# A change to a kernel

A Trainium2 kernel in raw Bass for eight cores. Each change is traced through the code before it is run; then its result is given, and at the end why.

## The inputs

From the reference program:

~~~python
kernel_name = 'mk_xattn_seq_d1_seqx_r4_fb2be4'
~~~

The reference program's inputs, by name, type and shape, before any split over the cores:

~~~text
x: float32 [64, 256, 320]
ctx_2048: float32 [64, 120, 512]
L0_xattn_to_q_w: float32 [320, 320]
L0_xattn_to_k_w: float32 [512, 320]
L0_xattn_to_v_w: float32 [512, 320]
L0_xattn_to_k_object_w: float32 [512, 320]
L0_xattn_to_v_object_w: float32 [512, 320]
L0_xattn_to_k_others_w: float32 [512, 320]
L0_xattn_to_v_others_w: float32 [512, 320]
L0_xattn_to_k_ip_w: float32 [512, 320]
L0_xattn_to_v_ip_w: float32 [512, 320]
L0_xattn_to_out_w: float32 [320, 320]
L0_xattn_to_out_b: float32 [320]
~~~

## The kernel

This version passes the check below. Parts that the changes do not touch are left out, as marked.

~~~python
import concourse.bass as bass
from concourse import mybir
from contextlib import ExitStack
F32 = mybir.dt.float32
F32R = mybir.dt.float32r
BF16 = mybir.dt.bfloat16
ALU = mybir.AluOpType
ACT = mybir.ActivationFunctionType
AX = mybir.AxisListType
NCORES = 8
ALL, S, C = 64, 256, 320
B = ALL // NCORES
CTX, NKEY = 512, 120
HEADS, HD = 20, 16
SEG = [(0, 77), (77, 4), (81, 4), (85, 35)]
NSEG = len(SEG)
SCALE = HD ** -0.5
P = 128
G = 5
NC = 3
SLOTS = 8 * NC
PARTS = 3
QPART = [0, 0, 0, 1, 1, 2]
KPART = [0, 1, 2, 0, 1, 0]
KEY_ROWS = ((0, 1, 2), (3, 4, 5))
NROW = HD * len(QPART)
SHIFT = PARTS * NSEG
PAIRS = HEADS // 2
KC = CTX // P
TXT, IPS = B * SEG[0][1], B * SEG[3][1]
SMALL = B * SEG[1][1]
HALF = B // 2
SMALLS = -1
KTILES = [(c, 0, HALF, 0) for c in range(NC)] + [(c, 0, B, 3) for c in range(NC)] + [(0, 0, B, SMALLS)] + [(c, HALF, HALF, 0) for c in range(NC)]
NKT = len(KTILES)
KT_SMALL = KTILES.index((0, 0, B, SMALLS))
KFIRST = KT_SMALL + 1
KBANK = (0, 1, 2, 3, 0, 1, 2, 3, 2, 3)
def k_bank_before(t):
    return max((u for u in range(t) if KBANK[u] == KBANK[t]), default=-1)
def tiles_of(first, count):
    return [(at, min(first + count - at, P)) for at in range(first, first + count, P)]
VTILES = [(0, *t) for t in tiles_of(0, TXT)] + [(3, *t) for t in tiles_of(0, IPS)] + [(SMALLS, 0, 2 * SMALL)]
NVT = len(VTILES)
VB, NV = 2, 3
TOK_A, TOK_B, WK_TXT, WQ, TOK_IP, WK_IP, WK_OBJ, WK_OTH, WV_IP, WV_TXT, WV_OBJ, WV_OTH, WO = range(13)
SPLITS = (WK_TXT, TOK_A, TOK_IP, WK_IP, WQ, TOK_B, WV_TXT, WV_IP, WO)
LATE_SPLITS = SPLITS[7:]
def split_number(item):
    return SPLITS.index(item) + 1
LOADS = (-374, -11, 218, 348, 429, 605, 868, 977)
INPUTS = (-151, 24, 340, 553, 732, 906, 1073, 1255)
QUERIES = (141, 262, 438, 610, 794, 992, 1168, 1342)
KEYS = (155, 176, 348, 551, 727, 926, 1099, 1268)
MAXIMUMS = (244, 416, 593, 778, 973, 1145, 1318, 1502)
SOFTMAX = (490, 673, 851, 1046, 1204, 1375, 1558, 1738)
SUMS = (703, 867, 1065, 1229, 1399, 1590, 1751, 1946)
WEIGHTS = (905, 1079, 1248, 1435, 1615, 1781, 1958, 2124)
OUTPUTS = (1246, 1510, 1635, 1809, 2002, 2116, 2323, 2681)
RESIDUALS = (594, 1035, 1453, 1605, 1726, 1903, 2047, 2156)
def at(origin, *steps):
    return tuple(tuple(t + step for t in origin) for step in steps)
X_LOAD = at(LOADS, 0)
X_AT = at(INPUTS, 0)
X_LOW = at(INPUTS, 26)
Q_AT = at(QUERIES, 0, 27, 43)
Q_HIGH = at(QUERIES, 17, 37, 69)
Q_LEFT = at(QUERIES, 11, 54, 87)
Q_MID = at(QUERIES, 58, 81, 87)
Q_LOW = at(QUERIES, 89, 96, 103)
Q_LOAD = at(QUERIES, -29, -26, -17)
K_LOAD = at(KEYS, 0, 18)
MAX_AT = at(MAXIMUMS, 0, 26, 54, 75, 93)
MAXIMA = at(MAXIMUMS, 35, 64, 78, 111, 113)
MAX_HIGH = at(MAXIMUMS, 137)
MAX_LEFT = at(MAXIMUMS, 142)
MAX_MID = at(MAXIMUMS, 147)
MAX_LOW = at(MAXIMUMS, 150)
MT_AT = at(MAXIMUMS, 162)
MT_COPY = at(MAXIMUMS, 178)
M_LOAD = at(MAXIMUMS, 111)
SCORES = at(SOFTMAX, 0, 11, 45, 46, 70, 85, 98, 115, 138, 144)
EXPS = at(SOFTMAX, 19, 41, 68, 70, 90, 92, 109, 130, 150, 169)
DENS = at(SUMS, 0)
DEN_COPY = at(SUMS, 31)
INVERT = at(SUMS, 75)
INV_HIGH = at(SUMS, 82)
INV_LEFT = at(SUMS, 73)
INV_MID = at(SUMS, 117)
INV_LOW = at(SUMS, 101)
INV_STACK = at(SUMS, 20, 46, 59)
NORMS = at(WEIGHTS, 0, 6, 33, 53, 67, 76, 109, 116, 129, 135)
NORMALISE = at(WEIGHTS, 35, 58, 71, 83, 103, 111, 134, 138, 176, 179)
V_LOAD = at(WEIGHTS, -223)
V_FILL = at(WEIGHTS, -68)
ATTENDS = at(WEIGHTS, 119, 187, 223)
T_COPY = at(WEIGHTS, 128, 209, 260)
T_LOW = at(WEIGHTS, 154, 213, 244)
BIAS_AT = at(OUTPUTS, -58)
O_AT = at(OUTPUTS, 0, 51)
FINISH = at(OUTPUTS, 35, 85)
OUT_STORE = at(OUTPUTS, 4)
RES_LOAD = at(RESIDUALS, 0)
WO_LOAD = -2857
SPLIT_AT = (315, 350)
K_AT = (-1087, -344, -73)
KEY_HIGH = (-1194, 141, 334)
KEY_REST = (-1190, 145, 338)
KEY_MID = (-833, 238, 490)
KEY_LOW = (-829, 242, 494)
V_AT = (-948, -493, -438, -152, 311, 329, 344, 353, 550)
V_PAD = (-1213, -833, -537, 5, 351, 358, 401, 443, 554)
V_STORE = (-580, -316, -25, 216, 362, 408, 500, 589, 604)
BEGIN, END = -2877, 2806
CHUNKS = ((0, 8), (8, 16), (16, HEADS))
def due(times, now):
    for x, row in enumerate(times):
        for b in range(B):
            if row[b] == now:
                yield b, x
def once(times, now):
    return [x for x, t in enumerate(times) if t == now]
def turns(**times):
    order = sorted((row[b], name, b, x) for name, step in times.items() for b in range(B) for x, row in enumerate(step))
    order = [(name, b, x) for _, name, b, x in order]
    return dict(zip(order[1:], order))
def slot(n):
    g, j = divmod(n, 4)
    return 3 * (4 * (g % 2) + j) + g // 2
def cross_attention(nc, source, out):
    x_t, k_shift = source["x_t"], source["k_shift"]
    v_rows = {s: nc.dram_tensor(f"v_rows{s}", [B, n, C], F32, kind="Internal").ap() for s, n in ((0, SEG[0][1]), (SMALLS, 2 * SEG[1][1]), (3, SEG[3][1]))}
    ctx = ExitStack()
    with ctx:
        def sb(name, shape, dt):
            return ctx.enter_context(nc.sbuf_tensor(name, shape, dt))
        def split_in_place(stack, name, shape):
            with nc.sbuf_tensor(f"{name}_land", shape, F32) as land:
                pass
            return land, stack.enter_context(nc.sbuf_tensor(f"{name}_lo", shape, F32R))
        def ps(name, shape, dt):
            return ctx.enter_context(nc.psum_tensor(name, shape, dt))
        def sem(name):
            return ctx.enter_context(nc.semaphore(name))
        def ring(name, n):
            return [sem(f"{name}{i}") for i in range(n)]
        R, HB, PB = 3, 2, 3
        wq_hi = sb("wq_hi", [P, NC, NC * P], F32R)
        wq_land, wq_lo = split_in_place(ctx, "wq", [P, NC, NC * P])
        wo_hi = sb("wo_hi", [P, NC, C], F32R)
        wo_land, wo_lo = split_in_place(ctx, "wo", [P, NC, C])
        bias_sb = sb("bias_sb", [P, C], F32)
        den_sb = sb("den_sb", [NKEY, G, 32], F32)
        bcast_sb = sb("bcast_sb", [NROW, 8, NKEY], BF16)
        ident = sb("ident_sb", [P, P], BF16)
        halves = sb("halves", [P, 2], F32)
        x_sb = sb("x_sb", [P, 2, NC, S], F32)
        x_hi = sb("x_hi", [P, NC, S], F32R)
        x_lo = sb("x_lo", [P, NC - 1, S], F32R)
        q_part = sb("q_part", [P, PARTS, NC, S], BF16)
        q_rest = sb("q_rest", [P, NC, S], F32)
        q_stack = sb("q_stack", [NROW + SHIFT, R, SLOTS, S], BF16)
        k_blk = sb("k_blk", [P, PARTS, B, NC, NKEY], BF16)
        k_stack = sb("k_stack", [NROW + SHIFT, R, SLOTS, NKEY], BF16)
        m_sb = sb("m_sb", [P, R, 2, NC, NSEG, 8], F32)
        m_rest = sb("m_rest", [P, 2 * NC, NSEG * 8], F32)
        m_part = sb("m_part", [P, 2 * NC, PARTS, NSEG * 8], BF16)
        m_t = sb("m_t", [SHIFT * 8, NC, S], BF16)
        with ExitStack() as early:
            def esb(name, shape, dt):
                return early.enter_context(nc.sbuf_tensor(name, shape, dt))
            wk_hi = esb("wk_hi", [P, KC, NC * P], F32R)
            wk_land, wk_lo = split_in_place(early, "wk", [P, KC, NC * P])
            rest = esb("rest", [P, 2, 512], F32)
            small_k = esb("small_k", [2 * SMALL, NC * P], F32)
            small_order = esb("small_order", [2 * SMALL, 2 * SMALL], F32)
            esb("early_end", [P, 640], F32)
            ip_hi = esb("ip_hi", [P, KC, IPS], F32R)
            ip_land, ip_lo = split_in_place(early, "ip", [P, KC, IPS])
            txt_hi = esb("txt_hi", [P, KC, TXT], F32R)
            txt_land, txt_lo = split_in_place(early, "txt", [P, KC, TXT])
            wip_hi = esb("wip_hi", [P, KC, NC * P], F32R)
            wip_land, wip_lo = split_in_place(early, "wip", [P, KC, NC * P])
            wv_hi = esb("wv_hi", [P, KC, C], F32R)
            wv_land, wv_lo = split_in_place(early, "wv", [P, KC, C])
            obj_land = esb("obj_land", [P, KC, NC * P], F32)
            oth_land = esb("oth_land", [P, KC, NC * P], F32)
            small_tok = esb("small_tok", [P, KC, 2 * SMALL], F32)
            v_raw = esb("v_raw", [P, NV, C], F32)
        p_sb = sb("p_sb", [NKEY, PB, HEADS, S], F32)
        v_land = sb("v_land", [NKEY, C], F32)
        v_sb = sb("v_sb", [NKEY, HB, HEADS, 32], F32)
        xres = sb("xres", [P, HB, 2, C], F32)
        den = sb("den", [P, S], F32)
        inv = sb("inv", [P, S], F32)
        inv_rest = sb("inv_rest", [P, S], F32)
        inv_part = sb("inv_part", [P, PARTS, S], BF16)
        inv_stack = sb("inv_stack", [NROW, HB, 4, S], BF16)
        t_raw = sb("t_raw", [P, S], F32)
        att_hi = sb("att_hi", [P, HB, NC, S], F32R)
        att_lo = sb("att_lo", [P, HB, NC, S], F32R)
        a_ps = ps("a_ps", [P, 2, 512], F32)
        b_ps = ps("b_ps", [P, 2, 2, S], F32)
        r_ps = ps("r_ps", [P, 2, 2, S], F32)
        q_ps = ps("q_ps", [P, 512], F32)
        t_ps = ps("t_ps", [P, 512], F32)
        k_ps = [a_ps[:, 0, :], a_ps[:, 1, :]] + [b_ps[:, i, :, :].rearrange("p a q -> p (a q)") for i in range(2)]
        v_ps = [r_ps[:, i, :, :].rearrange("p a q -> p (a q)") for i in range(2)]
        consts_in = sem("consts_in")
        bias_in = sem("bias_in")
        raw_in = ring("raw_in", WO + 1)
        raw_high, raw_low, proj_low = sem("raw_high"), sem("raw_low"), sem("proj_low")
        small_in = sem("small_in")
        k_proj, k_hi, k_rest, k_mid, k_lo = (sem(n) for n in ("k_proj", "k_hi", "k_rest", "k_mid", "k_lo"))
        small_proj, small_copied = sem("small_proj"), sem("small_copied")
        v_proj, v_cast = sem("v_proj"), sem("v_cast")
        v_out = ring("v_out", NV)
        shift_in = sem("shift_in")
        zeroed = sem("zeroed")
        x_in = ring("x_in", 2)
        k_in, xres_in = ring("k_in", R), ring("xres_in", HB)
        v_in, v_clear, v_filled = sem("v_in"), sem("v_clear"), sem("v_filled")
        x_high = sem("x_high")
        x_low = sem("x_low")
        q_in, m_in = ring("q_in", R), ring("m_in", R)
        stored = ring("stored", HB)
        q_done = sem("q_done")
        q_hi, q_mid = sem("q_hi"), sem("q_mid")
# ... lines 229 to 250 left out
        biased = sem("biased")
        out_done = sem("out_done")
        block = ctx.enter_context(nc.Block())
        def raw_ready(eng, item):
            eng.wait_ge(raw_in[item], 16)
        def v_stores(i, v):
            return sum(32 if VTILES[t][0] == SMALLS else 16 for t in range(i, v, NV))
        def context_done(eng):
            eng.wait_ge(v_proj, NVT)
            for i in range(NV):
                eng.wait_ge(v_out[i], v_stores(i, NVT))
        q_turn = turns(project=Q_AT, turn=MT_AT, out=O_AT)
        t_turn = turns(sums=DENS, attend=ATTENDS)
        def mt_bank():
            return q_ps[0:SHIFT * 8, 0:NC * S // 2].bitcast(BF16).rearrange("p (c q) -> p c q", c=NC)
        def out_bank(b, half):
            return a_ps[:, half, :] if b == B - 1 else q_ps
        def norm_bank(n):
            return r_ps[0:NKEY, n % 2, :, :]
        def score_bank(n):
            return b_ps[0:NKEY, n % 2, :, :]
        def q_bank(b, c):
            return (q_ps, t_ps, r_ps[:, 0, :, :].rearrange("p a q -> p (a q)"))[c] if b == 0 else q_ps
        def run(early, step):
            early()
            for now in range(BEGIN, END):
                step(now)
        def splits(now):
            return [LATE_SPLITS[x] for x in once(SPLIT_AT, now)]
        def k_view(part, t):
            c, b0, nb, s = KTILES[t]
            if s == SMALLS:
                at, n = SEG[1]
                return k_blk[:, part, :, :, at:at + 2 * n].rearrange("p b c n -> p c b n")
            at, n = SEG[s]
            return k_blk[:, part, b0:b0 + nb, c, at:at + n]
        def k_result(t):
            c, b0, nb, s = KTILES[t]
            if s == SMALLS:
                return k_ps[KBANK[t]][:, 0:NC * 2 * SMALL].rearrange("p (c b n) -> p c b n", c=NC, b=B)
            return k_ps[KBANK[t]][:, 0:nb * SEG[s][1]].rearrange("p (b n) -> p b n", b=nb)
        def k_left(t):
            c, b0, nb, s = KTILES[t]
            if s == SMALLS:
                return rest[:, t % 2, 0:NC * 2 * SMALL].rearrange("p (c b n) -> p c b n", c=NC, b=B)
            return rest[:, t % 2, 0:nb * SEG[s][1]].rearrange("p (b n) -> p b n", b=nb)
        HALVES = {TOK_A: slice(0, TXT // 2), TOK_B: slice(TXT // 2, TXT)}
        def raw_view(item):
            if item in HALVES:
                return txt_land[:, :, HALVES[item]]
            tensor, n = {
                WQ: (wq_land, NC * P), TOK_IP: (ip_land, IPS), WK_IP: (wip_land, NC * P), WK_TXT: (wk_land, NC * P),
                WK_OBJ: (obj_land, NC * P), WK_OTH: (oth_land, NC * P), WV_IP: (wip_land, C), WV_TXT: (wv_land, C),
                WV_OBJ: (obj_land, C), WV_OTH: (oth_land, C), WO: (wo_land, C),
            }[item]
            return tensor[:, :, 0:n]
        def high_view(item):
            if item in HALVES:
                return txt_hi[:, :, HALVES[item]]
            return {
                WQ: wq_hi[:, :, :], WO: wo_hi[:, :, :], TOK_IP: ip_hi[:, :, :], WK_IP: wip_hi[:, :, :], WK_TXT: wk_hi[:, :, :],
                WV_IP: wip_hi[:, :, 0:C], WV_TXT: wv_hi[:, :, :],
            }[item]
        def low_view(item):
            if item in HALVES:
                return txt_lo[:, :, HALVES[item]]
            return {
                WQ: wq_lo[:, :, :], WO: wo_lo[:, :, :], TOK_IP: ip_lo[:, :, :], WK_IP: wip_lo[:, :, :], WK_TXT: wk_lo[:, :, :],
                WV_IP: wip_lo[:, :, 0:C], WV_TXT: wv_lo[:, :, :],
            }[item]
        A_BANKS = [((0, 0), (0, 1)), ((0, 2), (0, 3)), ((1, 0), (1, 1)), ((1, 2), (1, 3)), ((0, 4), (1, 4))]
        sources = {
            WQ: source["wq"], TOK_IP: source["ctx_ip"], WK_IP: source["wk3"], TOK_A: source["ctx_txt"][:, 0:TXT // 2],
            TOK_B: source["ctx_txt"][:, TXT // 2:TXT], WK_TXT: source["wk0"], WK_OBJ: source["wk1"], WK_OTH: source["wk2"],
            WV_IP: source["wv3"], WV_TXT: source["wv0"], WV_OBJ: source["wv1"], WV_OTH: source["wv2"], WO: source["wo"],
        }
        @block.sync
        def _(sp):
            def load_x(b):
                if b >= 2:
                    sp.wait_ge(x_low, 2 * (b - 1))
                sp.dma_start(x_sb[:, b % 2, :, :], x_t[b:b + 1, :, :, :].rearrange("o p c q -> (o p) c q")).then_inc(x_in[b % 2], 16)
            def load_raw(item):
                sp.dma_start(raw_view(item), sources[item].rearrange("(k p) n -> p k n", p=P)).then_inc(raw_in[item], 16)
            def early():
                for item in (WK_TXT, TOK_A, TOK_IP, WK_IP):
                    load_raw(item)
                load_x(0)
                load_raw(WQ)
                sp.dma_start(small_tok[:, :, :], source["ctx_small"].rearrange("(k p) n -> p k n", p=P)).then_inc(small_in, 16)
                sp.dma_start(small_order[:, :], source["small_order"]).then_inc(small_in, 16)
                for item in (WK_OBJ, WK_OTH, TOK_B, WV_TXT):
                    load_raw(item)
                for name, dst in (("ident", ident), ("e_den", den_sb), ("e_bcast", bcast_sb), ("wo_rows", halves)):
                    sp.dma_start(dst[:], source[name]).then_inc(consts_in, 16)
                load_x(1)
                for part in range(PARTS):
                    stack_queries(0, part)
                first_keys()
                load_value_weights()
                for i in range(R):
                    sp.dma_start(k_stack[NROW:, i, :, :], k_shift).then_inc(shift_in, 16)
                load_x(2)
            def load_value_weights():
                sp.wait_ge(k_proj, KT_SMALL)
                sp.wait_ge(small_proj, 1)
                for item in (WV_IP, WV_OBJ, WV_OTH):
                    load_raw(item)
            def first_keys():
                for row, part_done in ((0, k_hi), (3, k_hi), (1, k_mid), (2, k_lo)):
                    sp.wait_ge(part_done, KFIRST)
                    sp.dma_start(k_stack[row:NROW:len(KPART), 0, :, :], k_blk[:, KPART[row], 0, :, :]).then_inc(k_in[0], 16)
            def next_x(b, _):
                if b > 2:
                    load_x(b)
            def stack_keys(b, half):
                i = b % R
                if b >= R and half == 0:
                    sp.wait_ge(b_done, PAIRS * (b - R + 1))
                sp.wait_ge(k_lo, KFIRST if b < HALF else NKT)
                for row in KEY_ROWS[half]:
                    sp.dma_start(k_stack[row:NROW:len(KPART), i, :, :], k_blk[:, KPART[row], b, :, :]).then_inc(k_in[i], 16)
            def next_keys(b, half):
                if b > 0:
                    stack_keys(b, half)
            def stack_queries(b, part):
                i = b % R
                if b >= R and part == 0:
                    sp.wait_ge(b_done, PAIRS * (b - R + 1))
                sp.wait_ge((q_hi, q_mid, q_lo)[part], 3 * b + 3)
                for row in [r for r in range(len(QPART)) if QPART[r] == part]:
                    sp.dma_start(q_stack[row:NROW:len(QPART), i, :, :], q_part[:, part, :, :]).then_inc(q_in[i], 16)
            def next_queries(b, part):
                if b > 0:
                    stack_queries(b, part)
            def stack_maxima(b, _):
                i = b % R
                sp.wait_ge(mt_copied, b + 1)
                for c in range(NC):
                    sp.dma_start(q_stack[NROW:, i, c:SLOTS:NC, :], m_t[:, c, :]).then_inc(m_in[i], 16)
            def stack_inverses(b, part):
                i = b % HB
                if b >= HB and part == 0:
                    sp.wait_ge(r_done, PAIRS * (b - HB + 1))
                sp.wait_ge((i_hi, i_mid, i_lo)[part], b + 1)
                sp.dma_start(inv_stack[32 * part:32 * part + 32, i, :, :], inv_part[:, part, :]).then_inc(inv_in[i], 16)
            def load_values(b, _):
                if b == 0:
                    context_done(sp)
                else:
                    sp.wait_ge(v_filled, b)
                for s, rows in v_rows.items():
                    at, n = SEG[1][0] if s == SMALLS else SEG[s][0], rows.shape[1]
                    sp.dma_start(v_land[at:at + n, :], rows[b:b + 1, :, :].rearrange("o n d -> (o n) d")).then_inc(v_in, 16)
            def load_output_weights():
                load_raw(WO)
                sp.dma_start(bias_sb[:, :], source["bias"]).then_inc(bias_in, 16)
            def load_residual(b, _):
                i = b % HB
                if b >= HB:
                    sp.wait_ge(stored[i], 16 * (b // HB))
                sp.dma_start(xres[:, i, :, :], source["x"][b:b + 1, :, :].rearrange("o (p h) c -> (o p) h c", h=2)).then_inc(xres_in[i], 16)
            def store_result(b, _):
                i = b % HB
                sp.wait_ge(out_done, 2 * b + 2)
                sp.dma_start(out[b:b + 1, :, :].rearrange("o (p h) c -> (o p) h c", h=2), xres[:, i, :, :]).then_inc(stored[i], 16)
            def iteration(now):
                steps = [
                    (X_LOAD, next_x),
                    (INV_STACK, stack_inverses),
                    (Q_LOAD, next_queries),
                    (K_LOAD, next_keys),
                    (V_LOAD, load_values),
                    (M_LOAD, stack_maxima),
                    (RES_LOAD, load_residual),
                    (OUT_STORE, store_result),
                ]
                for times, step in steps:
                    for b, x in due(times, now):
                        step(b, x)
                if now == WO_LOAD:
                    load_output_weights()
            run(early, iteration)
            for i in range(HB):
                sp.wait_ge(stored[i], 16 * len(range(i, B, HB)))
        NCONST = 16 * 4
        @block.tensor
        def _(pe):
            def q_bank_free(name, b, x):
                before, b, x = q_turn.get((name, b, x), (None, 0, 0))
                if before == "project":
                    pe.wait_ge(q_hi, 3 * b + x + 1)
                elif before == "turn":
                    pe.wait_ge(mt_copied, b + 1)
                elif before == "out":
                    pe.wait_ge(out_done, 2 * b + x + 1)
            def t_bank_free(name, b, x):
                before, b, x = t_turn.get((name, b, x), (None, 0, 0))
                if before == "sums":
                    pe.wait_ge(d_copied, b + 1)
                elif before == "attend":
                    pe.wait_ge(t_copied, 3 * b + x + 1)
            def project_q(b, c):
                if c == 0:
                    pe.wait_ge(raw_low, split_number(WQ))
                    pe.wait_ge(x_low, 2 * b + 2)
                if b > 0:
                    q_bank_free("project", b, c)
                col = slice(c * P, (c + 1) * P)
                q = q_bank(b, c)[:, 0:S]
                for k in range(NC):
                    nc.tensor.matmul(q, wq_hi[:, k, col], x_hi[:, k, :], start=(k == 0), stop=False)
                    if k < NC - 1:
                        nc.tensor.matmul(q, wq_hi[:, k, col], x_lo[:, k, :], start=False, stop=False)
                for k in range(NC):
                    last = nc.tensor.matmul(q, wq_lo[:, k, col], x_hi[:, k, :], start=False, stop=(k == NC - 1))
                last.then_inc(q_done, 1)
            def next_q(b, c):
                if b > 0:
                    project_q(b, c)
            def scores_for_max(b, a):
                i = b % R
                if a == 0:
                    pe.wait_ge(q_in[i], 16 * len(QPART) * (b // R + 1))
                    pe.wait_ge(k_in[i], 16 * len(KPART) * (b // R + 1))
                    if b == 0:
                        pe.wait_ge(k_rest, KT_SMALL)
                if a > 0 or b > 0:
                    pe.wait_ge(max_done, 5 * b + a)
                for bank, (half, g) in enumerate(A_BANKS[a]):
                    for j in range(4):
                        at = slot(4 * g + j)
                        last = nc.tensor.matmul(a_ps[:, bank, j * NKEY:(j + 1) * NKEY],
                                                q_stack[0:NROW, i, at, half * P:(half + 1) * P],
                                                k_stack[0:NROW, i, at, :], start=True, stop=True)
                last.then_inc(a_done, 1)
            def transpose_max(b, _):
                pe.wait_ge(m_lo, b + 1)
                if b == 0:
                    pe.wait_ge(consts_in, NCONST)
                q_bank_free("turn", b, 0)
                for c in range(NC):
                    for half in range(2):
                        last = nc.tensor.transpose(mt_bank()[:, c, half * P:(half + 1) * P],
                                                   m_part[:, NC * half + c, :, :].rearrange("p a s -> p (a s)"), ident[:, :])
                last.then_inc(mt_done, 1)
            def scores(b, u):
                i, n = b % R, PAIRS * b + u
                if u == 0:
                    pe.wait_ge(shift_in, 16 * R)
                    if b == 0:
                        pe.wait_ge(k_rest, NKT)
                    pe.wait_ge(m_in[i], 48 * (b // R + 1))
                if n >= 2:
                    pe.wait_ge(exp_done, n - 1)
                for h in range(2):
                    at = slot(2 * u + h)
                    last = nc.tensor.matmul(score_bank(n)[:, h, :], k_stack[:, i, at, :], q_stack[:, i, at, :], start=True, stop=True)
                last.then_inc(b_done, 1)
            def reciprocals(b, u):
                i, n = b % HB, PAIRS * b + u
                if u == 0:
                    pe.wait_ge(inv_in[i], 16 * PARTS * (b // HB + 1))
                if n >= 2:
                    pe.wait_ge(p_done, n - 1)
                r = norm_bank(n)
                for h in range(2):
                    g, j = divmod(2 * u + h, 4)
                    last = nc.tensor.matmul(r[:, h, :], bcast_sb[:, 4 * (g // 4) + j, :], inv_stack[:, i, g % 4, :], start=True, stop=True)
                last.then_inc(r_done, 1)
            def denominators(b, _):
                pe.wait_ge(exp_done, PAIRS * (b + 1))
                t_bank_free("sums", b, 0)
                for n in range(HEADS):
                    g, j = divmod(n, 4)
                    last = nc.tensor.matmul(t_ps[32 * j:32 * j + 32, 0:S], den_sb[:, g, :], p_sb[:, b % PB, n, :],
                                            start=(g == 0), stop=(g == G - 1), tile_position=(0, 32 * j), skip_group_check=True)
                last.then_inc(d_done, 1)
            def attend(b, c):
                i = b % HB
                first, end = CHUNKS[c]
                pe.wait_ge(p_done, PAIRS * b + end // 2)
                if c == 0:
                    pe.wait_ge(v_filled, b + 1)
                t_bank_free("attend", b, c)
                for n in range(first, end):
                    g, j = divmod(n, 4)
                    last = nc.tensor.matmul(t_ps[32 * j:32 * j + 32, 0:S], v_sb[:, i, n, :], p_sb[:, b % PB, n, :],
                                            start=(g % 2 == 0), stop=(g % 2 == 1 or g == G - 1), tile_position=(0, 32 * j), skip_group_check=True)
                last.then_inc(v_done, 1)
            def project_out(b, half):
# ... lines 542 to 556 left out
            def iteration(now):
                steps = [
                    (NORMS, reciprocals),
                    (SCORES, scores),
                    (Q_AT, next_q),
                    (ATTENDS, attend),
                    (MT_AT, transpose_max),
                    (O_AT, project_out),
                    (MAX_AT, scores_for_max),
                    (DENS, denominators),
                ]
                for times, step in steps:
                    for b, x in due(times, now):
                        step(b, x)
                for x in once(K_AT, now):
                    k_tile(KFIRST + x)
                for v in once(V_AT, now):
                    v_tile(v)
            def product(out, left, right, done, lows_ready):
                terms = ((0, 0), (0, 1), (1, 0))
                for at, (x, y) in enumerate(terms):
                    if at == 1:
                        pe.wait_ge(raw_low, lows_ready)
                    for k in range(KC):
                        last = nc.tensor.matmul(out, left[x](k), right[y](k),
                                                start=(k == 0 and at == 0), stop=(k == KC - 1 and at == len(terms) - 1))
                last.then_inc(done, 1)
            def small_keys():
                pe.wait_ge(small_in, 32)
                pe.wait_ge(q_hi, 2)
                raw_ready(pe, WK_OBJ)
                raw_ready(pe, WK_OTH)
                for k in range(KC):
                    for item, row in ((WK_OBJ, 0), (WK_OTH, SMALL)):
                        last = nc.tensor.matmul(t_ps[row:row + SMALL, 0:NC * P], small_tok[:, k, row:row + SMALL], raw_view(item)[:, k, :],
                                                start=(k == 0), stop=(k == KC - 1), tile_position=(0, row), skip_group_check=True)
                last.then_inc(small_proj, 1)
# ... lines 594 to 601 left out
                    last.then_inc(k_proj, 1)
                    return
                ready = split_number(TOK_B if b0 > 0 else TOK_A if s == 0 else WK_IP)
                pe.wait_ge(raw_high, ready)
                n = SEG[s][1]
                weight = (wk_hi, wk_lo) if s == 0 else (wip_hi, wip_lo)
                src = (txt_hi, txt_lo) if s == 0 else (ip_hi, ip_lo)
                product(k_ps[KBANK[t]][:, 0:nb * n], [lambda k, x=x: x[:, k, c * P:(c + 1) * P] for x in weight],
                        [lambda k, x=x: x[:, k, b0 * n:(b0 + nb) * n] for x in src], k_proj, ready)
            def v_tile(v):
                s, at, n = VTILES[v]
                if v >= VB:
                    pe.wait_ge(v_cast, v - VB + 1)
                out = v_ps[v % VB]
                if s == SMALLS:
                    for k in range(KC):
                        for item, row in ((WV_OBJ, 0), (WV_OTH, SMALL)):
                            raw_ready(pe, item)
                            last = nc.tensor.matmul(out[row:row + SMALL, 0:C], small_tok[:, k, row:row + SMALL], raw_view(item)[:, k, :],
                                                    start=(k == 0), stop=(k == KC - 1), tile_position=(0, row), skip_group_check=True)
                    last.then_inc(v_proj, 1)
                    return
                if v == 0:
                    pe.wait_ge(q_hi, NC)
                ready = split_number(WV_TXT if s == 0 else WV_IP)
                pe.wait_ge(raw_high, ready)
                weight = (wv_hi, wv_lo) if s == 0 else (wip_hi, wip_lo)
                src = (txt_hi, txt_lo) if s == 0 else (ip_hi, ip_lo)
                product(out[0:n, 0:C], [lambda k, x=x: x[:, k, at:at + n] for x in src],
                        [lambda k, x=x: x[:, k, 0:C] for x in weight], v_proj, ready)
            def early():
                for t in range(NC + 1):
                    k_tile(t)
                for c in range(NC):
                    project_q(0, c)
                for t in range(NC + 1, KT_SMALL):
                    k_tile(t)
                small_keys()
                k_tile(KT_SMALL)
            run(early, iteration)
        @block.scalar
        def _(act):
            def first_keys():
                for row, part_done in ((5, k_hi), (4, k_mid)):
                    act.wait_ge(part_done, KFIRST)
                    act.dma_start(k_stack[row:NROW:len(KPART), 0, :, :], k_blk[:, KPART[row], 0, :, :]).then_inc(k_in[0], 16)
            def high_x(b):
                act.wait_ge(x_in[b % 2], 16 * (b // 2 + 1))
                nc.scalar.activation(x_hi[:, :, :], x_sb[:, b % 2, :, :], ACT.Copy).then_inc(x_high, 1)
            def next_x(b, _):
                if b > 0:
                    act.wait_ge(q_done, 3 * b)
                    high_x(b)
            def high_q(b, c):
                act.wait_ge(q_done, 3 * b + c + 1)
                if b > 0:
                    act.wait_ge(q_in[(b - 1) % R], 16 * len(QPART) * ((b - 1) // R + 1))
                nc.scalar.activation(q_part[:, 0, c, :], q_bank(b, c)[:, 0:S], ACT.Copy)
                nc.scalar.activation(q_rest[:, c, :], q_bank(b, c)[:, 0:S], ACT.Copy).then_inc(q_hi, 1)
            def next_high_q(b, c):
                if b > 0:
                    high_q(b, c)
            def mid_q(b, c):
                act.wait_ge(q_left, 3 * b + c + 1)
                nc.scalar.activation(q_part[:, 1, c, :], q_rest[:, c, :], ACT.Copy).then_inc(q_mid, 1)
            def next_mid_q(b, c):
                if b > 0:
                    mid_q(b, c)
            def exponentials(b, u):
                act.wait_ge(b_done, PAIRS * b + u + 1)
                if b == 0 and u == 0:
                    act.wait_ge(k_lo, NKT)
                if b == 1 and u == 0:
                    context_done(act)
                if b >= PB:
                    act.wait_ge(v_done, 3 * (b - PB) + u // 4 + 1)
                nc.scalar.activation(p_sb[:, b % PB, 2 * u:2 * u + 2, :], score_bank(PAIRS * b + u), ACT.Exp, scale=SCALE).then_inc(exp_done, 1)
            def high_max(b, _):
                act.wait_ge(max_done, 5 * b + 5)
                if b > 0:
                    act.wait_ge(mt_done, b)
                nc.scalar.activation(m_part[:, :, 0, :], m_sb[:, b % R, :, :, :, :].rearrange("p a c s h -> p (a c) (s h)"), ACT.Copy).then_inc(m_hi, 1)
            def mid_max(b, _):
                act.wait_ge(m_left, b + 1)
                nc.scalar.activation(m_part[:, :, 1, :], m_rest[:, :, :], ACT.Copy).then_inc(m_mid, 1)
            def copy_max(b, _):
                act.wait_ge(mt_done, b + 1)
                if b > 0:
                    act.wait_ge(m_in[(b - 1) % R], 48 * ((b - 1) // R + 1))
                nc.scalar.activation(m_t[:, :, :], mt_bank(), ACT.Copy).then_inc(mt_copied, 1)
            def copy_den(b, _):
                if b == 0:
                    context_done(act)
                act.wait_ge(d_done, b + 1)
                if b > 0:
                    act.wait_ge(recip_done, b)
                nc.scalar.activation(den[:, :], t_ps[:, 0:S], ACT.Copy).then_inc(d_copied, 1)
            def high_inv(b, _):
                act.wait_ge(recip_done, b + 1)
                if b > 0:
                    act.wait_ge(inv_in[(b - 1) % HB], 16 * PARTS * ((b - 1) // HB + 1))
                    act.wait_ge(i_left, b)
                nc.scalar.activation(inv_part[:, 0, :], inv[:, :], ACT.Copy).then_inc(i_hi, 1)
            def mid_inv(b, _):
                act.wait_ge(i_left, b + 1)
                nc.scalar.activation(inv_part[:, 1, :], inv_rest[:, :], ACT.Copy).then_inc(i_mid, 1)
            def copy_attention(b, c):
                i = b % HB
                act.wait_ge(v_done, 3 * b + c + 1)
                if c == 0 and b >= HB:
                    act.wait_ge(o_done, 2 * b - 2 * HB + 2)
                if c > 0 or b > 0:
                    act.wait_ge(t_low, 3 * b + c)
                nc.scalar.activation(att_hi[:, i, c, :], t_ps[:, 0:S], ACT.Copy)
                nc.scalar.activation(t_raw[:, :], t_ps[:, 0:S], ACT.Copy).then_inc(t_copied, 1)
            def iteration(now):
                steps = [
                    (EXPS, exponentials),
                    (INV_MID, mid_inv),
                    (X_AT, next_x),
                    (Q_HIGH, next_high_q),
                    (INV_HIGH, high_inv),
                    (MT_COPY, copy_max),
                    (T_COPY, copy_attention),
                    (Q_MID, next_mid_q),
                    (MAX_HIGH, high_max),
                    (DEN_COPY, copy_den),
                    (MAX_MID, mid_max),
                ]
                for times, step in steps:
                    for b, x in due(times, now):
                        step(b, x)
                for item in splits(now):
                    high_raw(item)
                for x in once(KEY_HIGH, now):
                    high_k(KFIRST + x)
                for x in once(KEY_MID, now):
                    mid_k(KFIRST + x)
                for v in once(V_STORE, now):
                    store_v(v)
            def store_v(v):
                s, at, n = VTILES[v]
                act.wait_ge(v_cast, v + 1)
                rows = v_raw[0:n, v % NV, :]
                if s != SMALLS:
                    to = v_rows[s].rearrange("b n d -> (b n) d")
                    act.dma_start(to[at:at + n, :], rows).then_inc(v_out[v % NV], 16)
                    return
                for first in (0, 1):
                    to = v_rows[s][:, first * SEG[1][1]:(first + 1) * SEG[1][1], :]
                    act.dma_start(to, rows[first * SMALL:(first + 1) * SMALL, :]).then_inc(v_out[v % NV], 16)
            def high_raw(item):
                raw_ready(act, item)
                nc.scalar.activation(high_view(item), raw_view(item), ACT.Copy).then_inc(raw_high, 1)
            def high_k(t):
                act.wait_ge(k_proj, t + 1)
                nc.scalar.activation(k_view(0, t), k_result(t), ACT.Copy).then_inc(k_hi, 1)
            def mid_k(t):
                act.wait_ge(k_rest, t + 1)
                nc.scalar.activation(k_view(1, t), k_left(t), ACT.Copy).then_inc(k_mid, 1)
            def early():
                for item in (WK_TXT, TOK_A, TOK_IP):
                    high_raw(item)
                high_k(0)
                mid_k(0)
                high_raw(WK_IP)
                high_x(0)
                high_k(1)
                mid_k(1)
                high_raw(WQ)
                for t in range(2, NC + 1):
                    high_k(t)
                    mid_k(t)
                for c in range(NC):
                    high_q(0, c)
                high_raw(TOK_B)
                for c in range(2):
                    mid_q(0, c)
                    high_k(NC + 1 + c)
                    mid_k(NC + 1 + c)
                mid_q(0, 2)
                act.wait_ge(small_proj, 1)
                nc.scalar.activation(small_k[:, :], t_ps[0:2 * SMALL, 0:NC * P], ACT.Copy).then_inc(small_copied, 1)
                high_raw(WV_TXT)
                high_k(KT_SMALL)
                mid_k(KT_SMALL)
                first_keys()
            run(early, iteration)
        @block.vector
        def _(dve):
            for i in range(R):
                nc.vector.memset(m_sb[:, i, :, :, :, :], 0.0).then_inc(zeroed, 1)
            def maxima(b, a):
                i = b % R
                dve.wait_ge(a_done, 5 * b + a + 1)
                if a == 0 and b >= R:
                    dve.wait_ge(m_left, b - R + 1)
                src = a_ps[:, :, 0:4 * NKEY].rearrange("p a (j n) -> p a j n", j=4)
                (h0, g0), (h1, g1) = A_BANKS[a]
                def dst(s0, s1):
                    m = m_sb[:, i, :, g0 // 2, s0:s1, :].rearrange("p q s (e j) -> p q e j s", e=2)
                    if h0 == h1:
                        return m[:, h0, :, :, :]
                    return m[:, :, 0, :, :]
                for first, count in ((0, 1), (3, 1)):
                    at, n = SEG[first]
                    nc.vector.tensor_reduce(dst(first, first + 1), src[:, :, :, at:at + n], AX.X, ALU.max)
                at, n = SEG[1]
                small = src[:, :, :, at:at + 2 * n].rearrange("p a j (s n) -> p a j s n", s=2)
                nc.vector.tensor_reduce(dst(1, 3), small, AX.X, ALU.max).then_inc(max_done, 1)
            def invert(b, _):
                dve.wait_ge(d_copied, b + 1)
                if b > 0:
                    dve.wait_ge(i_left, b)
                nc.vector.reciprocal(inv[:, :], den[:, :]).then_inc(recip_done, 1)
            def normalise(b, u):
                dve.wait_ge(r_done, PAIRS * b + u + 1)
                both = p_sb[:, b % PB, 2 * u:2 * u + 2, :]
                nc.vector.tensor_tensor(both, norm_bank(PAIRS * b + u), both, ALU.mult).then_inc(p_done, 1)
            def finish(b, half):
                i = b % HB
                dve.wait_ge(o_done, 2 * b + half + 1)
                if half == 0:
                    dve.wait_ge(biased, b + 1)
                nc.vector.tensor_tensor(xres[:, i, half, :], out_bank(b, half)[:, 0:C], xres[:, i, half, :], ALU.add).then_inc(out_done, 1)
            def iteration(now):
                steps = [
                    (FINISH, finish),
                    (INVERT, invert),
                    (NORMALISE, normalise),
                    (MAXIMA, maxima),
                ]
                for times, step in steps:
                    for b, x in due(times, now):
                        step(b, x)
                for v in once(V_PAD, now):
                    pad(v)
                for x in once(KEY_REST, now):
                    rest_of_k(KFIRST + x)
                for item in splits(now - 10):
                    low_raw(item)
                    if item == WO:
                        low_projection()
            def low_raw(item):
                dve.wait_ge(raw_high, split_number(item))
                nc.vector.tensor_tensor(low_view(item), raw_view(item), high_view(item), ALU.subtract).then_inc(raw_low, 1)
            def rest_of_k(t):
                dve.wait_ge(k_hi, t + 1)
                if t >= 2:
                    dve.wait_ge(k_lo, t - 1)
                nc.vector.tensor_tensor(k_left(t), k_result(t), k_view(0, t), ALU.subtract).then_inc(k_rest, 1)
            def pad(v):
                s, at, n = VTILES[v]
                dve.wait_ge(v_proj, v + 1)
                if v >= NV:
                    dve.wait_ge(v_out[v % NV], v_stores(v % NV, v))
                nc.vector.tensor_copy(v_raw[0:n, v % NV, :], v_ps[v % VB][0:n, 0:C]).then_inc(v_cast, 1)
            def low_projection():
                dve.wait_ge(consts_in, NCONST)
                dve.wait_ge(raw_low, split_number(WO))
                nc.vector.tensor_scalar_mul(wo_hi[:, 2, :], wo_hi[:, 2, :], halves[:, 0:1]).then_inc(proj_low, 1)
                nc.vector.tensor_scalar_mul(wo_lo[:, 2, :], wo_lo[:, 2, :], halves[:, 1:2]).then_inc(proj_low, 1)
                dve.wait_ge(proj_low, 2)
                nc.vector.tensor_tensor(wo_lo[:, 2, :], wo_lo[:, 2, :], wo_hi[:, 2, :], ALU.add).then_inc(proj_low, 1)
# ... lines 866 to 882 left out
        def _(pool):
            def left_q(b, c):
                pool.wait_ge(q_hi, 3 * b + c + 1)
                nc.gpsimd.tensor_tensor(q_rest[:, c, :], q_rest[:, c, :], q_part[:, 0, c, :], ALU.subtract).then_inc(q_left, 1)
            def low_q(b, c):
                pool.wait_ge(q_mid, 3 * b + c + 1)
                nc.gpsimd.tensor_tensor(q_part[:, 2, c, :], q_rest[:, c, :], q_part[:, 1, c, :], ALU.subtract).then_inc(q_lo, 1)
            def next_left_q(b, c):
                if b > 0:
                    left_q(b, c)
            def next_low_q(b, c):
                if b > 0:
                    low_q(b, c)
            def left_max(b, _):
                pool.wait_ge(m_hi, b + 1)
                if b > 0:
                    pool.wait_ge(m_lo, b)
                nc.gpsimd.tensor_tensor(m_rest[:, :, :], m_sb[:, b % R, :, :, :, :].rearrange("p a c s h -> p (a c) (s h)"),
                                        m_part[:, :, 0, :], ALU.subtract).then_inc(m_left, 1)
            def low_max(b, _):
                pool.wait_ge(m_mid, b + 1)
                nc.gpsimd.tensor_tensor(m_part[:, :, 2, :], m_rest[:, :, :], m_part[:, :, 1, :], ALU.subtract).then_inc(m_lo, 1)
            def left_inv(b, _):
                pool.wait_ge(i_hi, b + 1)
                if b > 0:
                    pool.wait_ge(i_lo, b)
                nc.gpsimd.tensor_tensor(inv_rest[:, :], inv[:, :], inv_part[:, 0, :], ALU.subtract).then_inc(i_left, 1)
            def low_inv(b, _):
                pool.wait_ge(i_mid, b + 1)
                nc.gpsimd.tensor_tensor(inv_part[:, 2, :], inv_rest[:, :], inv_part[:, 1, :], ALU.subtract).then_inc(i_lo, 1)
            def low_x(b):
                pool.wait_ge(x_high, b + 1)
                nc.gpsimd.tensor_tensor(x_lo[:, :, :], x_sb[:, b % 2, 0:2, :], x_hi[:, 0:2, :], ALU.subtract).then_inc(x_low, 1)
                pool.wait_ge(x_low, 2 * b + 1)
                nc.gpsimd.tensor_tensor(x_hi[P // 2:P, 2, :], x_sb[P // 2:P, b % 2, 2, :], x_hi[P // 2:P, 2, :], ALU.subtract).then_inc(x_low, 1)
                pool.wait_ge(x_low, 2 * b + 2)
            def next_x(b, _):
                if b > 0:
                    low_x(b)
            def add_bias(b, _):
                i = b % HB
                pool.wait_ge(bias_in, 16)
                pool.wait_ge(xres_in[i], 16 * (b // HB + 1))
                nc.gpsimd.tensor_tensor(xres[:, i, :, :], xres[:, i, :, :], bias_sb[:, :].unsqueeze(1).broadcast_to([P, 2, C]), ALU.add).then_inc(biased, 1)
            def fill_values(b, _):
                i = b % HB
# ... lines 929 to 940 left out
            def low_attention(b, c):
                i = b % HB
                pool.wait_ge(t_copied, 3 * b + c + 1)
                nc.gpsimd.tensor_tensor(att_lo[:, i, c, :], t_raw[:, :], att_hi[:, i, c, :], ALU.subtract).then_inc(t_low, 1)
            def iteration(now):
                steps = [
                    (INV_LEFT, left_inv),
                    (Q_LEFT, next_left_q),
                    (T_LOW, low_attention),
                    (MAX_LOW, low_max),
                    (X_LOW, next_x),
                    (INV_LOW, low_inv),
                    (MAX_LEFT, left_max),
                    (Q_LOW, next_low_q),
                    (BIAS_AT, add_bias),
                    (V_FILL, fill_values),
                ]
                for times, step in steps:
                    for b, x in due(times, now):
                        step(b, x)
                for x in once(KEY_LOW, now):
                    low_k(KFIRST + x)
            def low_k(t):
                pool.wait_ge(k_mid, t + 1)
                nc.gpsimd.tensor_tensor(k_view(2, t), k_left(t), k_view(1, t), ALU.subtract).then_inc(k_lo, 1)
            def early():
                low_k(0)
                low_x(0)
                for t in range(1, NC + 1):
                    low_k(t)
                for c in range(NC):
                    left_q(0, c)
                for c in range(2):
                    low_q(0, c)
                    low_k(NC + 1 + c)
                low_q(0, 2)
                low_k(KT_SMALL)
# ... lines 978 to 985 left out
    for s, (at, n) in enumerate(SEG):
# ... lines 987 to 999 left out
def kernel(**inputs):
# ... lines 1001 to 1005 left out
    def head_columns(m):
        full = np.zeros((m.shape[0], NC * 8, HD), m.dtype)
        full[:, :HEADS] = m.reshape(-1, HEADS, HD)
        return np.ascontiguousarray(full.reshape(-1, NC, 8, HD).transpose(0, 1, 3, 2)).reshape(-1, NC * P)
    def query_blocks(x):
        rows = x.reshape(B, P, 2, C).transpose(0, 3, 2, 1).reshape(B, C, S)
        rows = np.concatenate([rows, rows[:, 2 * P:]], axis=1)
        return rows.reshape(B, NC, P, S).transpose(0, 2, 1, 3)
    def tokens(context, first, n, batches):
        part = context[:, first:first + n].reshape(B // batches, batches * n, CTX)
        return part.transpose(0, 2, 1)
# ... lines 1017 to 1039 left out
    aps = {n[3:]: nc.dram_tensor(n, v.shape, mybir.dt.from_np(v.dtype), kind="ExternalInput").ap() for n, v in cores[0].items()}
    out = nc.dram_tensor("out", (B, S, C), F32, kind="ExternalOutput").ap()
# ... lines 1042 to 1045 left out
~~~

## The check

Each version is built for the chip and then run in the instruction-level simulator with its race detector on. The run must end, and the outputs must be finite and agree with the reference within bounds. A version can fail by a data race, a semaphore race, a deadlock, NaN or inf, wrong values, a read of memory that it has not written, or a refusal by the build. The simulator fills memory that was never written with NaN and refuses most reads of bytes that still belong to an earlier tile.

## Change 1, to the kernel above

~~~diff
--- before.py
+++ after.py
@@ -99,8 +99,8 @@
 BIAS_AT = at(OUTPUTS, -58)
 O_AT = at(OUTPUTS, 0, 51)
 FINISH = at(OUTPUTS, 35, 85)
-OUT_STORE = at(OUTPUTS, 4)
-RES_LOAD = at(RESIDUALS, 0)
+OUT_STORE = at(OUTPUTS, 115)
+RES_LOAD = at(OUTPUTS, -170)
 WO_LOAD = -2857
 SPLIT_AT = (315, 350)
 K_AT = (-1087, -344, -73)
@@ -405,15 +405,6 @@
             def load_output_weights():
                 load_raw(WO)
                 sp.dma_start(bias_sb[:, :], source["bias"]).then_inc(bias_in, 16)
-            def load_residual(b, _):
-                i = b % HB
-                if b >= HB:
-                    sp.wait_ge(stored[i], 16 * (b // HB))
-                sp.dma_start(xres[:, i, :, :], source["x"][b:b + 1, :, :].rearrange("o (p h) c -> (o p) h c", h=2)).then_inc(xres_in[i], 16)
-            def store_result(b, _):
-                i = b % HB
-                sp.wait_ge(out_done, 2 * b + 2)
-                sp.dma_start(out[b:b + 1, :, :].rearrange("o (p h) c -> (o p) h c", h=2), xres[:, i, :, :]).then_inc(stored[i], 16)
             def iteration(now):
                 steps = [
                     (X_LOAD, next_x),
@@ -422,8 +413,6 @@
                     (K_LOAD, next_keys),
                     (V_LOAD, load_values),
                     (M_LOAD, stack_maxima),
-                    (RES_LOAD, load_residual),
-                    (OUT_STORE, store_result),
                 ]
                 for times, step in steps:
                     for b, x in due(times, now):
@@ -714,6 +703,15 @@
                     act.wait_ge(t_low, 3 * b + c)
                 nc.scalar.activation(att_hi[:, i, c, :], t_ps[:, 0:S], ACT.Copy)
                 nc.scalar.activation(t_raw[:, :], t_ps[:, 0:S], ACT.Copy).then_inc(t_copied, 1)
+            def load_residual(b, _):
+                i = b % HB
+                if b >= HB:
+                    act.wait_ge(stored[i], 16 * (b // HB))
+                act.dma_start(xres[:, i, :, :], source["x"][b:b + 1, :, :].rearrange("o (p h) c -> (o p) h c", h=2)).then_inc(xres_in[i], 16)
+            def store_result(b, _):
+                i = b % HB
+                act.wait_ge(out_done, 2 * b + 2)
+                act.dma_start(out[b:b + 1, :, :].rearrange("o (p h) c -> (o p) h c", h=2), xres[:, i, :, :]).then_inc(stored[i], 16)
             def iteration(now):
                 steps = [
                     (EXPS, exponentials),
@@ -727,6 +725,8 @@
                     (MAX_HIGH, high_max),
                     (DEN_COPY, copy_den),
                     (MAX_MID, mid_max),
+                    (RES_LOAD, load_residual),
+                    (OUT_STORE, store_result),
                 ]
                 for times, step in steps:
                     for b, x in due(times, now):
~~~

### Trace

1. Hunks in order.
 - Hunk 1: `OUT_STORE` goes from OUTPUTS+4 to +115. `RES_LOAD` goes from RESIDUALS to OUTPUTS-170.
 - Hunks 2, 3: `load_residual`, `store_result` and their step entries leave SP. The waits on `stored[i]` and `out_done` go with them.
 - Hunks 4, 5: both appear on ACT with the same waits and increments, last in its step list. Buffers: `xres`, `out`. Semaphores: `xres_in`, `stored`, `out_done`.

2. New times.
 - Loads: 1076, 1340, 1465, 1639, 1832, 1946, 2153, 2511.
 - Stores: 1361, 1625, 1750, 1924, 2117, 2231, 2438, 2796.
 - `END` is 2806 and exclusive, so b=7's store is emitted. SP's tail waits for `16 * len(range(i, B, HB))` = 64 on each ring, and four stores per ring supply it.

3. Does a load on ACT wait for a store behind it on ACT? Load 2 (1465) needs store 0 (1361); load 3 (1639) needs store 1 (1625); load 4 (1832) needs 1750; load 5 (1946) needs 1924; load 6 (2153) needs 2117; load 7 (2511) needs 2231. Every store is issued first.

4. Does bias receive its load? `add_bias` sits at OUTPUTS-58 on Pool, and the load at -170 on ACT. For b=0, `xres_in[0] >= 16`; for b=2, 32; for b=7, `xres_in[1] >= 64`, its fourth load. `finish` then waits for `biased`, so the add cannot precede the bias.

5. Can ACT, stopped in a store, hold back its own producer? Store b needs `out_done` 2b+2, from `finish` at +85, fed by PE at +51 and Pool at -58. Copies that output needs, `T_COPY` up to WEIGHTS+260, come earlier: 1165 against 1246 for b=0, 2041 against 2116 for b=5, 2384 against 2681 for b=7.

6. SP runs ahead of ACT in places, which could close a longer cycle. `Q_LOAD` for b=7 starts at SP time 1313 and waits for `q_hi` 24, made at ACT time 1411, behind store 0 at 1361. Store 0 needs PE only up to 1297 and DVE up to 1331. PE by then has asked for `m_in` of b=4 (SP 1084), `inv_in` of b=2 (last at SP 1124) and queries up to b=5. None lies behind SP 1313.

7. Store 1 at 1625 lies inside two such windows. `M_LOAD` b=7 (SP 1613) waits for `MT_COPY` at 1680; `INV_STACK` b=5 (SP 1610) waits for `INV_HIGH` at 1672. PE work up to 1561 needs maxima of b=6 (SP 1429) and inverses of b=3 (SP 1288), both before 1610. The other stores fall outside the windows of `INV_STACK`: 1419-1516, 1771-1868, 1966-2063.

8. The q bank shares `out_done`. Order near the end is out(2,0) 1635, turn(7) 1664, out(2,1) 1686. The turn needs `finish(2,0)` at 1670, and out(2,1) needs `MT_COPY` at 1680. Store 2 is at 1750, after that copy, so ACT does not block it. `copy_attention` for b=3 at 1563 waits for `o_done` 4, made at 1561, ahead of store 1.

9. `xres` is allocated after the `early` stack closes and can overlay context buffers. Is ACT's first write ordered after their readers? Before 1076 ACT has run `act.wait_ge(k_lo, NKT)` at 509 and `context_done(act)` at 692, which waits for all `v_proj` and all `v_out`. `product` waits for `raw_low`, so the splits come before `v_proj`; v_raw's stores are covered by `v_out`. This guard is later than the old load's position at 594.

10. `xres` reuse: load b waits for the full count of `stored` from b-2, and that store waited for both `finish` halves. The Trainium skill's DMA page says queue order alone does not order dependent DMAs and that the full completion count does; each dependence here has that wait. Each store on a ring follows a waited predecessor, so counts of 16 cannot mix. `xres_in` likewise has one load in flight per ring.

11. Legality: both DMAs are F32 to F32 between DRAM and SBUF, with no cast or accumulation. ACT already issues DMAs, and the skill puts plain copies on SP or ACT. Shapes and views are unchanged; `source`, `out`, `stored` and `xres_in` are in the enclosing scope. `RESIDUALS` is merely unused. The `project_out` and `fill_values` bodies are left out and not guessed at.

12. No fault was found. The riskiest access is store 0 at 1361, amid b=7's query casts; `act.wait_ge(out_done, 2 * b + 2)` orders its read, and its producers sit at 1297 and 1331 without needing later ACT work. The forecast is that the check passes.

Verdict before the run: it passes the check (chance of passing: 93 in 100).

### Result

The version passed the check. It also gave the right result on a Trainium2 chip.

## Why change 1 passed

A near version deadlocked:

~~~text
DeadlockException: Deadlock detected!
simulate(): machine quiescent with 43 timeline(s) still parked — deadlock:
  core 0 I-1515: parked on SemWait { wait: SyncWait { sync_type: semaphore, id: 169, ant_name: Some("d_copied"), wait_mode: sem_ge_imm, wait_value: Some(4), wait_reg: None }, receive_overhead_ns: 29 }
  core 0 I-268: parked on SemWait { wait: SyncWait { sync_type: semaphore, id: 155, ant_name: Some("q_mid"), wait_mode: sem_ge_imm, wait_value: Some(21), wait_reg: None }, receive_overhead_ns: 0 }
[cut]
~~~

From that version to this one:

~~~diff
--- before.py
+++ after.py
@@ -100,6 +100,6 @@
 O_AT = at(OUTPUTS, 0, 51)
 FINISH = at(OUTPUTS, 35, 85)
-OUT_STORE = at(OUTPUTS, 4)
-RES_LOAD = at(RESIDUALS, 0)
+OUT_STORE = at(OUTPUTS, 115)
+RES_LOAD = at(OUTPUTS, -170)
 WO_LOAD = -2857
 SPLIT_AT = (315, 350)
~~~

ACT runs its waits in the order in which they are issued, so a store parked there holds back every later copy. The delicate place is store 0, which waits for `out_done` 2. That count comes from `finish(0, 1)` on DVE at 1331. On the same queue `invert(3)` comes first, at 1304, and waits for `d_copied` 4, made by ACT's `copy_den(3)` at 1260. `OUT_STORE = at(OUTPUTS, 115)` puts store 0 at 1361, behind that copy.

The near version's `at(OUTPUTS, 4)` put it at 1250, ahead of the copy. The store waits for DVE, DVE waits for the copy, and the copy stands behind the store. PE closes the loop too: `attend(1, 1)` at 1266 follows `sums(3)` on the t bank, so it needs `d_copied` 4 before `project_out(0, 1)` at 1297. The message shows `d_copied` 4 parked; it does not say whether that is DVE or PE. It also shows `q_mid` 21, SP's `stack_queries(6, 1)`, whose last cast on ACT is at 1255, again behind 1250.

In the original kernel the same early store was safe because it sat on SP, where no `copy_den` queues behind it. The rule comes from the code's per-engine order and the message. The load's move is not in this cycle: load 1 came at 1035, load 2 only at 1453.

The trace in hindsight. The forecast was right. Steps 6 and 7 carried it: they ask which work each producer needs while ACT is parked in a store, and their times recount correctly. The gap is in steps 5 and 12. Step 5 lists only "Copies that output needs", the `T_COPY` casts, and not the work queued ahead of `finish` on DVE and of `project_out` on PE. Step 12's "without needing later ACT work" is true, yet `copy_den(3)` at 1260, `invert(3)` at 1304 and `d_copied` 4 are never named. Step 8 takes `o_done` 4 at 1561 from the times, since the body of `project_out` is left out. The pass settles the doubts about SP's windows and about the `xres` overlay in step 9, for the check and for the chip run reported.

To carry over. When a DMA with a wait moves onto a compute engine's queue, list every instruction that stands before its producer on the producer's own queues, and check that each count they need from the new engine is issued there before the moved wait.
